# A change to a kernel

A Trainium2 kernel in raw Bass. Each change is traced through the code before it is run; then its result is given, and at the end why.

## The inputs

From the reference program:

~~~python
kernel_name = 'mk_seq_preln_d2_jaxref_r8_9b059a'
~~~

The reference program's inputs, by name, type and shape:

~~~text
L0_attn_x: bfloat16 [1, 2048, 256]
L0_attn_W_qkv: bfloat16 [256, 768]
L0_attn_b_qkv: bfloat16 [768]
L0_attn_W_out: bfloat16 [256, 256]
L0_attn_b_out: bfloat16 [256]
L0_ffn_router_w: float32 [2048, 256]
L0_ffn_router_b: float32 [2048]
L0_ffn_expert_w: float32 [8, 256, 256]
L0_ffn_expert_b: float32 [8, 256]
L1_attn_d_kv_w: float32 [64, 256]
L1_attn_d_kv_b: float32 [64]
L1_attn_u_k_w: float32 [2048, 64]
L1_attn_u_k_b: float32 [2048]
L1_attn_u_v_w: float32 [2048, 64]
L1_attn_u_v_b: float32 [2048]
L1_attn_d_q_w: float32 [64, 256]
L1_attn_d_q_b: float32 [64]
L1_attn_u_q_w: float32 [2048, 64]
L1_attn_u_q_b: float32 [2048]
L1_attn_qr_w: float32 [1024, 64]
L1_attn_qr_b: float32 [1024]
L1_attn_out_w: float32 [256, 2048]
L1_attn_out_b: float32 [256]
L1_ffn_SU_ug: float32 [256]
L1_ffn_SU_dp: float32 [1024]
L1_ffn_Wscale_ug: float32 [2048]
L1_ffn_Wscale_dp: float32 [256]
L1_ffn_W_up: float32 [1024, 256]
L1_ffn_W_gate: float32 [1024, 256]
L1_ffn_W_down: float32 [256, 1024]
~~~

## The kernel

This version passes the check below. Parts that the changes do not touch are left out, as marked.

~~~python
from contextlib import ExitStack
import concourse.bass as bass
from concourse import mybir
F32 = mybir.dt.float32
BF16 = mybir.dt.bfloat16
F32R = mybir.dt.float32r
ACT = mybir.ActivationFunctionType
ALU = mybir.AluOpType
AX_X = mybir.AxisListType.X
P = 128
BANK = 512
EPS = 1e-5
MASKED = -1e30
class Signal:
    def __init__(self, sem):
        self.sem, self.n, self.trip, self.per = sem, 0, None, 0
    def by(self, ins, step=1):
        ins.then_inc(self.sem, step)
        self.n += step
        return self.n
    def lift(self, eng):
        eng.sem_inc(self.sem, 1)
        self.n += 1
    def wait(self, eng, n=None):
        n = self.n if n is None else n
        eng.wait_ge(self.sem, n if self.trip is None else self.trip * self.per + n)
    def enter(self, trip, per):
        self.trip, self.per, self.start = trip, per, self.n
    def leave(self, trips):
        assert self.n - self.start == self.per, (self.n - self.start, self.per)
        self.n, self.trip = self.start + trips * self.per, None
def decoder_two_layers(nc, x_in, wq0, bq0, wk0, bk0, wv, bv, wout, bout, rwT, ewT, eb3, c_pick,
# ... lines 33 to 35 left out
    T, D = x_in.shape[1], x_in.shape[2]
    NT, KD, NB = T // P, D // P, T // BANK
    NH = 16
    HD = 16
    E, O = 8, D
    C = 64
    DH = 128
    INTER = wupT.shape[1]
    NI = INTER // P
    pe, dve, act, pool, sp = nc.tensor, nc.vector, nc.scalar, nc.gpsimd, nc.sync
    top = ExitStack()
    def sb(ctx, name, shape, dt=F32):
        return ctx.enter_context(nc.sbuf_tensor(name, shape, dt))
    def signal(name):
        return Signal(top.enter_context(nc.semaphore(name)))
    with top:
        psS = top.enter_context(nc.psum_tensor("psS", [P, 4 * BANK], F32))
        psT = [top.enter_context(nc.psum_tensor(f"psT{i}", [P, BANK], F32)) for i in range(2)]
        psO = top.enter_context(nc.psum_tensor("psO", [P, BANK], F32))
        psP = top.enter_context(nc.psum_tensor("psP", [P, BANK], F32))
        psTb = [t[:, :].bitcast(BF16) for t in psT]
        s_load0, s_load1, s_load2, s_load3 = (signal(f"s_load{i}") for i in range(4))
        s_store = signal("s_store")
        s_dve = signal("s_dve")
# ... lines 60 to 62 left out
        s_mm = signal("s_mm")
        s_ev = signal("s_ev")
        s_eva = signal("s_eva")
# ... lines 66 to 76 left out
        for sig in (s_sc, s_tr, s_pv):
# ... lines 78 to 80 left out
        def link(ins):
            s_dve.by(ins)
            s_dve.wait(dve)
        def load(sig, dst, src, eng=None):
            sig.by((eng or sp).dma_start(dst, src), 16)
        def broadcast(src):
            return src.partition_broadcast(P)
        ident = sb(top, "ident", [P, P])
        identb = sb(top, "identb", [P, P], BF16)
        x2 = sb(top, "x2", [P, NT, D])
# ... lines 91 to 93 left out
        load(s_load0, ident[:, :], c_ident)
        def layernorm(x, h):
            for t in range(NT):
                ins = dve.bn_stats(stats[:, t, :], x[:, t, :])
            link(ins)
            for t in range(NT):
                ins = dve.bn_aggr(mv[:, t, :], stats[:, t, :])
            link(ins)
            s_ln.by(dve.tensor_scalar(rstd[:, :], mv[:, :, 1], EPS, None, ALU.add))
            s_ln.wait(act)
            s_sq.by(act.activation(rstd[:, :], rstd[:, :], ACT.Sqrt))
            s_sq.wait(dve)
            link(dve.reciprocal(rstd[:, :], rstd[:, :]))
            for t in range(NT):
                s_h.by(dve.tensor_scalar(h[:, t, :], x[:, t, :], mv[:, t, 0:1], rstd[:, t:t + 1],
                                         ALU.subtract, ALU.mult))
        def to_features(h, hT, idn, dt):
            per = 4 if dt == F32 else 8
            first = s_h.n - NT
            jobs = [(t, k) for k in range(KD) for t in range(NT)]
            freed = [(s_ev, s_ev.n), (s_eva, s_eva.n)]
            for g in range(len(jobs) // per):
                bank = psT[g % 2][:, :] if dt == F32 else psTb[g % 2]
                freed[g % 2][0].wait(pe, freed[g % 2][1])
                for n, (t, k) in enumerate(jobs[g * per:(g + 1) * per]):
                    s_h.wait(pe, first + t + 1)
                    ins = pe.transpose(bank[:, n * P:(n + 1) * P], h[:, t, k * P:(k + 1) * P], idn)
                s_mm.by(ins)
                t0, k0 = jobs[g * per]
                dst = hT[:, k0, t0 * P:(t0 + per) * P]
                if g % 2:
                    s_mm.wait(act)
                    freed[1] = (s_eva, s_eva.by(act.copy(dst, bank[:, 0:per * P])))
                else:
                    s_mm.wait(dve)
                    freed[0] = (s_ev, s_ev.by(dve.tensor_copy(dst, bank[:, 0:per * P])))
            s_eva.wait(pe)
            s_ev.wait(pe)
        first_layer = ExitStack()
        pmax = sb(top, "pmax", [P, 4])
# ... lines 134 to 137 left out
        EO = E * O
# ... lines 139 to 142 left out
        with ExitStack() as L:
# ... lines 144 to 147 left out
            PAIRS, W = NH // 2, HD + 1
            wq_s, wk_s = (sb(L, f"{n}_s", [P, KD, PAIRS + 1, P], BF16) for n in ("wq", "wk"))
            bq_b, bk_b = (sb(L, f"{n}_b", [P, PAIRS + 1], BF16) for n in ("bq", "bk"))
            bq_f, bk_f = (sb(L, f"{n}_f", [P, PAIRS + 1]) for n in ("bq", "bk"))
# ... lines 152 to 174 left out
            N = ExitStack()
# ... lines 176 to 183 left out
            def round_part(s):
                s_load1.wait(act)
                s_rest.wait(act)
                rows = [slice(0, 96)] if s == 0 else [slice(32 * q, 32 * q + 32) for q in range(s, 3)]
                for dst, src in [(rw3[s][:, :, :], rf[:, :, :]), (ew3[s][:, :, :], ef[:, :, :]),
                                 *((b3[q, :], bf[q, :]) for q in rows)]:
                    s_cast.by(act.copy(dst, src))
            def take_off(s):
                s_cast.wait(pool)
                rows = slice(0, 96) if s == 0 else slice(64, 96)
                for src, part in ((rf[:, :, :], rw3[s][:, :, :]), (ef[:, :, :], ew3[s][:, :, :]), (bf[rows, :], b3[rows, :])):
                    own_steps()
                    s_rest.by(pool.tensor_tensor(src, src, part, ALU.subtract))
# ... lines 197 to 211 left out
            for t in range(NT):
                bank = (psO, psP)[t % 2]
                s_ev.wait(pe, freed[t % 2])
                for k in range(KD):
                    ins = pe.matmul(bank[:, 0:D], hAT[:, k, t * P:(t + 1) * P], wv_s[:, k, :],
                                    start=(k == 0), stop=(k == KD - 1))
                s_mm.by(ins)
                s_mm.wait(dve)
                freed[t % 2] = s_ev.by(dve.tensor_tensor(vtok[:, t, :, 0:HD], bank[:, 0:D].rearrange("p (h d) -> p h d", d=HD),
                                                         bv_s[:, :].rearrange("p (h d) -> p h d", d=HD), ALU.add))
            s_ev.wait(pe)
            s_ev.wait(pool)
            s_wp = signal("s_wp")
            s_vp = signal("s_vp")
# ... lines 226 to 245 left out
            def own_steps():
                for sig in (s_wp, s_vp, s_sh, s_rest):
                    sig.wait(pool)
            def take_pair(slot):
                s_pq.wait(pool)
                s_qk0.wait(pool)
                flat = lambda a: a.rearrange("p k a n -> p k (a n)")
                for dst, src in ((wq_p[:, :, :], flat(wq_s[:, :, slot, :])), (wk_p[:, :, :], flat(wk_s[:, :, slot, :])),
                                 (b_p[:, 0:1], bq_f[:, slot]), (b_p[:, 1:2], bk_f[:, slot])):
                    own_steps()
                    s_wp.by(pool.tensor_copy(dst, src))
# ... lines 257 to 397 left out
            PT = sb(L, "PT0", [P, 2, 4 * 3 * BANK + 10 * P], BF16)
# ... lines 399 to 405 left out
            with nc.Fori(0, PAIRS // 2) as two:
# ... lines 407 to 410 left out
                for par in range(2):
# ... lines 412 to 416 left out
                    def ahead():
                        yield from maxima(3, par, 0, 1 - par)
                        for c in range(3):
                            yield from maxima(c, 1 - par, c + 1, 1 - par)
# ... lines 421 to 423 left out
                    for c in range(4):
                        for h in range(2):
                            for q, _ in enumerate(exponentials0(par, c, h, u)):
# ... lines 427 to 429 left out
                                if q >= 1:
                                    next(waiting, None)
                                next(steps, None)
                                if q == 2 * c + 1:
# ... lines 434 to 445 left out
            for k in range(KD):
                for g in range(NT // 8):
                    s_ev.wait(pe)
                    for m in range(8):
                        ins = pe.transpose(psTb[0][:, m * P:(m + 1) * P], ctx0[:, g * 8 + m, k * P:(k + 1) * P], identb[:, :])
                    s_mm.by(ins)
                    s_mm.wait(dve)
                    s_ev.by(dve.tensor_copy(ctx0T[:, k, g * 8 * P:(g + 1) * 8 * P], psTb[0]))
            s_ev.wait(pe)
            freed = [s_ev.n] * 2
            for t in range(NT):
                bank = (psO, psP)[t % 2]
                s_ev.wait(pe, freed[t % 2])
                for k in range(KD):
                    ins = pe.matmul(bank[:, 0:D], ctx0T[:, k, t * P:(t + 1) * P], wout_s[:, k, :],
                                    start=(k == 0), stop=(k == KD - 1))
                s_mm.by(ins)
                s_mm.wait(dve)
                link(dve.tensor_tensor(x2[:, t, :], bank[:, 0:D], bout_s[:, :], ALU.add))
                freed[t % 2] = s_ev.by(dve.tensor_tensor(x1[:, t, :], x2[:, t, :], x1[:, t, :], ALU.add))
            s_ev.wait(dve)
            nc.all_engine_barrier()
        with ExitStack() as L:
# ... lines 469 to 474 left out
            two = sb(L, "two", [P, 2, 2, O])
# ... lines 476 to 486 left out
            to_features(hB, hBT, identb[:, :], BF16)
            def products(bank, t, parts, q, cols):
                for s in range(3):
                    for k in range(KD):
                        pe.matmul(bank, hBT[:, k, t * P:(t + 1) * P], parts[s][:, k, cols],
                                  start=(s == 0 and k == 0), stop=False)
                return pe.matmul(bank, pick[:, q, :], b3[:, cols], start=False, stop=True)
            def logits(t):
                s_lc.wait(pe)
                for j in range(4):
                    s_lg.by(products(psS[:, j * BANK:(j + 1) * BANK], t, rw3, 0, slice(j * BANK, (j + 1) * BANK)))
            def take_logits(t):
                if t >= 2:
                    s_e2.wait(act, 2 * (t - 1))
                    s_gap.wait(act, t - 1)
                for j in range(4):
                    s_lg.wait(act, 4 * t + j + 1)
                    s_lc.by(act.copy(Lg[:, t % 2, 2 * j:2 * j + 2, :],
                                     psS[:, j * BANK:(j + 1) * BANK].rearrange("p (e o) -> p e o", o=O)))
            def experts(t):
                s_mix.wait(pe)
                s_xs.wait(pe)
                for j, bank in enumerate((psT[0], psT[1], psO, psP)):
                    s_ex.by(products(bank[:, :], t, ew3, 1, slice(j * BANK, (j + 1) * BANK)))
            def best_pairs(t):
                Lt = Lg[:, t % 2, :, :]
                s_lc.wait(dve, 4 * t + 4)
                dve.tensor_tensor(hi4[:, :, :], Lt[:, 0:4, :], Lt[:, 4:8, :], ALU.max)
                link(dve.tensor_tensor(lo4[:, :, :], Lt[:, 0:4, :], Lt[:, 4:8, :], ALU.min))
                dve.tensor_tensor(tmp[:, :, :], hi4[:, 0:2, :], hi4[:, 2:4, :], ALU.min)
                link(dve.tensor_tensor(lo4[:, 0:2, :], lo4[:, 0:2, :], lo4[:, 2:4, :], ALU.max))
            def best_two(t):
# ... lines 519 to 526 left out
                s_sig.wait(dve)
                s_gap.by(dve.tensor_tensor(gap[:, :], best, second, ALU.subtract))
                s_gap.wait(act)
                act.activation(w12[:, b, 0, :], gap[:, :], ACT.Tanh, scale=0.5)
                s_sig.by(act.activation(w12[:, b, 1, :], gap[:, :], ACT.Sigmoid, scale=-1.0))
                s_gap.wait(pool)
                s_e2.wait(pool)
# ... lines 534 to 536 left out
                for m in range(2):
                    s_e2.wait(pool)
                    s_e2.by(pool.tensor_tensor(sel[:, b, :, m, :], Lg[:, b, :, :],
                                               two[:, b, m:m + 1, :].broadcast_to([P, E, O]), ALU.subtract))
            def weigh(t):
                b = t % 2
                s_sig.wait(dve)
                s_e2.wait(dve)
                for m in range(2):
                    ins = dve.scalar_tensor_tensor(out=sel[:, b, :, m, :], in0=sel[:, b, :, m, :], scalar=0.0,
                                                   in1=w12[:, b, m:m + 1, :].broadcast_to([P, E, O]), op0=ALU.is_ge, op1=ALU.mult)
                s_mu.by(ins)
                s_mu.wait(act)
                s_mix.wait(act)
                for e in range(E):
                    weights = sel[:, b, e, :, :].rearrange("p s o -> p (s o)")
                    s_cs.by(act.activation(weights, weights, ACT.Copy, accum_out=csum[:, b, e:e + 1]))
            def combine(t):
                b = t % 2
                s_cs.wait(dve)
                for e in range(E // 2):
                    s_ex.wait(dve, 4 * t + e // 2 + 1)
                    prev = x1[:, t, :] if e == 0 else x2[:, t, :]
                    ins = dve.scalar_tensor_tensor(out=x2[:, t, :], in0=psT[e // 2][:, (e % 2) * O:(e % 2 + 1) * O],
                                                   scalar=csum[:, b, e:e + 1], in1=prev, op0=ALU.mult, op1=ALU.add)
                    if e < E // 2 - 1:
                        link(ins)
                s_mp.wait(act)
                s_cs.wait(act)
                for e in range(E // 2, E):
                    bank = (psO, psP)[e // 2 - 2]
                    s_ex.wait(act, 4 * t + e // 2 + 1)
                    s_xs.by(act.activation(scaled[:, e - E // 2, :], bank[:, (e % 2) * O:(e % 2 + 1) * O], ACT.Copy,
                                           scale=csum[:, b, e:e + 1]))
                s_mix.by(ins)
                s_mix.wait(pool)
                for e in range(E // 2):
                    s_xs.wait(pool, 4 * t + e + 1)
                    s_mp.wait(pool)
                    s_e2.wait(pool)
                    s_mp.by(pool.tensor_tensor(x2[:, t, :], x2[:, t, :], scaled[:, e, :], ALU.add))
            logits(0)
            take_logits(0)
# ... lines 580 to 582 left out
                if t >= 1:
                    experts(t - 1)
                    weigh(t - 1)
                if t + 1 < NT:
                    logits(t + 1)
                if t < NT:
                    best_two(t)
                if t >= 1:
                    combine(t - 1)
                if t + 1 < NT:
                    take_logits(t + 1)
            s_mp.wait(dve)
            s_mix.wait(dve)
            nc.all_engine_barrier()
        first_layer.close()
        with ExitStack() as L:
            SLOTS = NH + 1
            SCALE = float(DH + C) ** -0.5
            latent, rotary = slice(C, 2 * C), slice(0, C)
            lat_hi = sb(L, "lat_hi", [P, T], F32R)
            lat_lo = sb(L, "lat_lo", [P, T], F32R)
            kv_both = sb(L, "kv_both", [P, NT, 2 * C], F32R)
            BT = sb(L, "BT", [P, SLOTS, D])
            fold_hi = sb(L, "fold_hi", [C, SLOTS, C], F32R)
            fold_lo = sb(L, "fold_lo", [C, SLOTS, C], F32R)
            beta = sb(L, "beta", [P, SLOTS])
            qr_hi = [sb(L, f"qr_hi{r}", [P, SLOTS, C], F32R) for r in range(2)]
            qr_lo = [sb(L, f"qr_lo{r}", [P, SLOTS, C], F32R) for r in range(2)]
            br = [sb(L, f"br{r}", [P, SLOTS]) for r in range(2)]
            trig = sb(L, "trig", [P, 2, T])
            for half in (rotary, latent):
                load(s_load3, trig[half, :, :], c_trig.rearrange("r p n -> p r n"))
            for r, src in enumerate((br1, br2)):
                for half in (rotary, latent):
                    load(s_load3, br[r][half, 0:NH], src)
            with ExitStack() as N:
                outw_s = sb(N, "outw_s", [P, NH, D])
                uv_s = sb(N, "uv_s", [P, NH, C])
                buv_s = sb(N, "buv_s", [P, NH])
                outb_s = sb(N, "outb_s", [P, D])
                blat_s = sb(N, "blat_s", [P, 1])
                dlat_s = sb(N, "dlat_s", [P, KD, P])
                load(s_load2, dlat_s[:, :, :], dlatT.rearrange("(k p) n -> p k n", p=P))
                load(s_load2, blat_s[:, :], blat)
                load(s_load2, outw_s[:, :, :], outwT.rearrange("(h p) n -> p h n", p=P))
                load(s_load2, uv_s[:, :, :], uv.rearrange("(h p) n -> p h n", p=P))
                load(s_load2, buv_s[:, :], buv)
                load(s_load2, outb_s[:, :], broadcast(outb))
                s_load2.wait(pe)
                s_load2.wait(dve)
                hC = sb(N, "hC", [P, NT, D])
                hCT = sb(N, "hCT", [P, KD, T])
                latf_s = sb(N, "latf", [P, T])
                latf = latf_s[:, :]
                layernorm(x2, hC)
                to_features(hC, hCT, ident[:, :], F32)
                for j in range(NB):
                    for k in range(KD):
                        ins = pe.matmul(psS[:, j * BANK:(j + 1) * BANK], dlat_s[:, k, :], hCT[:, k, j * BANK:(j + 1) * BANK],
                                        start=(k == 0), stop=(k == KD - 1))
                s_mm.by(ins)
                s_mm.wait(dve)
                link(dve.tensor_scalar(latf, psS[:, :], blat_s[:, 0:1], None, ALU.add))
                link(dve.tensor_copy(lat_hi[:, :], latf))
                link(dve.tensor_tensor(lat_lo[:, :], latf, lat_hi[:, :].bitcast(F32), ALU.subtract))
                s_dve.wait(pe)
                for g in range(NT // 4):
                    s_ev.wait(pe)
                    for m in range(4):
                        ins = pe.transpose(psT[0][:, m * P:(m + 1) * P], latf[:, (4 * g + m) * P:(4 * g + m + 1) * P], ident[:, :])
                    s_mm.by(ins)
                    s_mm.wait(dve)
                    kv = psT[0][:, :].rearrange("p (m c) -> p m c", c=P)[:, :, C:2 * C]
                    link(dve.tensor_copy(kv_both[:, 4 * g:4 * g + 4, 0:C], kv))
                    s_ev.by(dve.tensor_tensor(kv_both[:, 4 * g:4 * g + 4, C:2 * C], kv,
                                              kv_both[:, 4 * g:4 * g + 4, 0:C].bitcast(F32), ALU.subtract))
                for h in range(NH):
                    s_ev.wait(pe)
                    s_mm.by(pe.matmul(psO[0:C, 0:D], uv_s[:, h, :], outw_s[:, h, :], start=True, stop=True))
                    s_mm.wait(dve)
                    dve.tensor_copy(BT[0:C, h + 1, :], psO[0:C, 0:D])
                    s_ev.by(dve.tensor_copy(BT[C:2 * C, h + 1, :], psO[0:C, 0:D]))
                link(dve.memset(BT[:, 0, :], 0.0))
                for h in range(NH):
                    ins = pe.matmul(psP[:, 0:D], buv_s[:, h:h + 1].broadcast_to([P, P]), outw_s[:, h, :],
                                    start=(h == 0), stop=(h == NH - 1))
                s_mm.by(ins)
                s_mm.wait(dve)
                link(dve.tensor_tensor(outb_s[:, :], psP[:, 0:D], outb_s[:, :], ALU.add))
                for t in range(NT):
                    ins = dve.tensor_tensor(x2[:, t, :], x2[:, t, :], outb_s[:, :], ALU.add)
                link(ins)
                nc.all_engine_barrier()
            qk_hi = [sb(L, f"qk_hi{b}", [P, 2, T], F32R) for b in range(2)]
            qk_lo = [sb(L, f"qk_lo{b}", [P, 2, T], F32R) for b in range(2)]
            with ExitStack() as N:
                uq_s = sb(N, "uq_s", [P, NH, C])
                uk_s = sb(N, "uk_s", [P, NH, C])
                bq_s = sb(N, "bq_s", [P, NH])
                qr_s = [sb(N, f"qr_s{r}", [P, NH, C]) for r in range(2)]
                load(s_load3, uq_s[:, :, :], uq.rearrange("(h p) n -> p h n", p=P))
                load(s_load3, uk_s[:, :, :], uk.rearrange("(h p) n -> p h n", p=P))
                load(s_load3, bq_s[:, :], bq)
                for r, src in enumerate((qr1T, qr2T)):
                    for half in (rotary, latent):
                        load(s_load3, qr_s[r][half, :, :], src)
                s_load3.wait(pe)
                s_load3.wait(dve)
                for r in range(2):
                    dve.tensor_scalar(qr_s[r][rotary, :, :], qr_s[r][rotary, :, :], SCALE, None, ALU.mult)
                    link(dve.tensor_scalar(br[r][rotary, 0:NH], br[r][rotary, 0:NH], SCALE, None, ALU.mult))
                    link(dve.tensor_copy(qr_hi[r][:, 0:NH, :], qr_s[r][:, :, :]))
                    link(dve.tensor_tensor(qr_lo[r][:, 0:NH, :], qr_s[r][:, :, :], qr_hi[r][:, 0:NH, :].bitcast(F32), ALU.subtract))
                for g in range(2):
                    bank = psT[g]
                    for m in range(8):
                        ins = pe.matmul(bank[0:C, m * C:(m + 1) * C], uq_s[:, 8 * g + m, :], uk_s[:, 8 * g + m, :],
                                        start=True, stop=True)
                    s_mm.by(ins)
                    s_mm.wait(dve)
                    heads = slice(8 * g, 8 * g + 8)
                    src = bank[0:C, :].rearrange("p (h c) -> p h c", c=C)
                    link(dve.tensor_copy(fold_hi[:, heads, :], src))
                    link(dve.tensor_tensor(fold_lo[:, heads, :], src, fold_hi[:, heads, :].bitcast(F32), ALU.subtract))
                for h in range(NH):
                    ins = pe.matmul(psP[0:C, h:h + 1], uk_s[:, h, :], bq_s[:, h:h + 1], start=True, stop=True)
                s_mm.by(ins)
                s_mm.wait(dve)
                link(dve.memset(beta[:, :], 0.0))
                link(dve.tensor_copy(beta[latent, 0:NH], psP[0:C, 0:NH]))
                link(dve.tensor_scalar(beta[latent, 0:NH], beta[latent, 0:NH], SCALE, None, ALU.mult))
                for row in (beta, *br):
                    dve.tensor_copy(row[:, NH:SLOTS], row[:, 0:1])
                for w in (fold_hi, fold_lo, *qr_hi, *qr_lo):
                    link(dve.tensor_copy(w[:, NH:SLOTS, :], w[:, 0:1, :].bitcast(F32)))
                for b in range(2):
                    dve.tensor_copy(qk_hi[b][latent, 1, :], lat_hi[latent, :].bitcast(F32))
                    link(dve.tensor_copy(qk_lo[b][latent, 1, :], lat_lo[latent, :].bitcast(F32)))
                nc.all_engine_barrier()
            wr_hi = [sb(L, f"wr_hi{r}", [P, P], F32R) for r in range(2)]
            wr_lo = [sb(L, f"wr_lo{r}", [P, P], F32R) for r in range(2)]
            fh = sb(L, "fh", [C, 2, C], F32R)
            fl = sb(L, "fl", [C, 2, C], F32R)
            rot = [sb(L, f"rot{r}", [P, BANK]) for r in range(2)]
            whole = sb(L, "whole", [P, BANK])
            prob = sb(L, "prob", [P, 2, T])
            probT = sb(L, "probT", [P, NT, 2 * P], F32R)
            beta_h = sb(L, "beta_h", [P, 1])
            cT = sb(L, "cT", [P, P])
            part = sb(L, "part", [P, D])
            s_wt = signal("s_wt")
            s_pj = signal("s_pj")
            s_pd = signal("s_pd")
            s_qk = signal("s_qk")
            s_m0 = signal("s_m0")
            s_hi = signal("s_hi")
            s_lo = signal("s_lo")
            s_rd = signal("s_rd")
            s_ct = signal("s_ct")
            s_op = signal("s_op")
            s_aa = signal("s_aa")
            s_ac = signal("s_ac")
            s_pa = signal("s_pa")
            for w in (*wr_hi, *wr_lo):
                link(dve.tensor_scalar(w[:, :], ident[:, :], 0.0, None, ALU.mult))
            s_dve.wait(pool)
            for sig, eng in ((s_wt, pool), (s_qk, pool), (s_pj, pe), (s_op, pe), (s_pd, dve), (s_m0, dve), (s_hi, act),
                             (s_lo, dve), (s_rd, dve), (s_ct, dve), (s_ac, pool), (s_aa, act), (s_pa, act)):
                sig.lift(eng)
            s_hi.lift(act)
            def take_weights(slot):
# ... lines 754 to 758 left out
                for r in range(2):
                    for w, src in ((wr_hi[r], qr_hi[r]), (wr_lo[r], qr_lo[r])):
                        for rows in (rotary, latent):
                            s_wt.wait(pool)
                            s_wt.by(pool.tensor_copy(w[rows, rows], flat(src[rows, slot, :])))
                for w, src in ((fh, fold_hi), (fl, fold_lo)):
                    s_wt.wait(pool)
                    s_wt.by(pool.tensor_copy(w[:, :, :], src[:, slot, :].broadcast_to([C, 2, C])))
                s_wt.wait(pool)
                s_wt.by(pool.tensor_copy(beta_h[:, :], beta[:, slot]))
            def project(piece, slot, b):
                j, kind = divmod(piece, 3)
                cols = slice(j * BANK, (j + 1) * BANK)
                s_aa.wait(pe)
                s_pa.wait(pe)
                s_pd.wait(pe)
                s_wt.wait(pe)
                if kind < 2:
                    pe.matmul(psP[:, :], wr_lo[kind][:, :], lat_hi[:, cols], start=True, stop=False)
                    pe.matmul(psP[:, :], wr_hi[kind][:, :], lat_lo[:, cols], start=False, stop=False)
                    s_pj.by(pe.matmul(psP[:, :], wr_hi[kind][:, :], lat_hi[:, cols], start=False, stop=True))
                else:
                    pe.matmul(psP[:, :], fl[:, :, :].rearrange("p a n -> p (a n)"), lat_hi[0:C, cols], start=True, stop=False)
                    pe.matmul(psP[:, :], fh[:, :, :].rearrange("p a n -> p (a n)"), lat_lo[0:C, cols], start=False, stop=False)
                    s_pj.by(pe.matmul(psP[:, :], fh[:, :, :].rearrange("p a n -> p (a n)"), lat_hi[0:C, cols], start=False, stop=True))
            def read_piece(piece, slot, b):
                j, kind = divmod(piece, 3)
                cols = slice(j * BANK, (j + 1) * BANK)
                eng = dve if kind < 2 else act
                s_pj.wait(eng)
                s_qk.wait(eng, tok["read"][eng])
                if kind < 2:
                    s_pd.by(dve.scalar_tensor_tensor(out=rot[kind][:, :], in0=psP[:, :], scalar=br[kind][:, slot],
                                                     in1=trig[:, kind, cols], op0=ALU.add, op1=ALU.mult))
                else:
                    s_wt.wait(act)
                    act.activation(whole[latent, :], psP[latent, :], ACT.Identity, bias=beta_h[latent, 0:1], scale=SCALE)
                    s_sc.wait(act)
                    s_pa.by(act.activation(qk_hi[b][latent, 0, cols], psP[latent, :], ACT.Identity, bias=beta_h[latent, 0:1],
                                           scale=SCALE))
                if kind == 0:
                    return
# ... lines 801 to 805 left out
                if kind == 1:
                    for m, rows in enumerate((rotary, latent)):
                        hi, lo = qk_hi[b][rotary, m, cols], qk_lo[b][rotary, m, cols]
                        for dst in (hi, whole[rotary, :]):
# ... lines 810 to 818 left out
            def scores(n, j):
                b, i = (n // NT) % 2, n % NT
                q, k = slice(i * P, (i + 1) * P), slice(j * BANK, (j + 1) * BANK)
                bank = psS[:, j * BANK:(j + 1) * BANK]
                s_exp.wait(pe, tok["exp"][j // 2])
                if i == 0 and j == 0:
                    s_qk.wait(pe)
                pe.matmul(bank, qk_lo[b][:, 0, q], qk_hi[b][:, 1, k], start=True, stop=False)
                pe.matmul(bank, qk_hi[b][:, 0, q], qk_lo[b][:, 1, k], start=False, stop=False)
                s_sc.by(pe.matmul(bank, qk_hi[b][:, 0, q], qk_hi[b][:, 1, k], start=False, stop=True))
            def half_max(n, half):
                s_sc.wait(dve)
                s_m0.by(dve.tensor_reduce(pmax[:, half:half + 1], psS[:, half * 2 * BANK:(half + 1) * 2 * BANK], AX_X, ALU.max))
            def row_max(n):
                s_m0.wait(dve)
                s_exp.wait(dve)
                s_nm.by(dve.tensor_reduce(nmax[:, n % 2:n % 2 + 1], pmax[:, 0:2], AX_X, ALU.max, negate=True))
            def exponentials(n, half):
                p = n % 2
                if half == 0:
                    s_nm.wait(act)
                    s_tr.wait(act, tok["tr"])
                    s_rd.wait(act, tok["rd"])
                cols = slice(half * 2 * BANK, (half + 1) * 2 * BANK)
                tok["exp"][half] = s_exp.by(act.activation(prob[:, p, cols], psS[:, cols], ACT.Exp, bias=nmax[:, p:p + 1],
                                                           scale=1.0, accum_out=den[:, p, half:half + 1]))
            def turn(n, g):
                bank = psT[g % 2][:, :]
                s_exp.wait(pe, tok["exp_now"][g // 2])
                s_lo.wait(pe, tok["lo"][g % 2])
                for m in range(4):
                    ins = pe.transpose(bank[:, m * P:(m + 1) * P], prob[:, n % 2, (4 * g + m) * P:(4 * g + m + 1) * P],
                                       ident[:, :])
                tok["turned"][g] = s_tr.by(ins)
            def high(g):
                s_tr.wait(act, tok["turned"][g])
                s_pv.wait(act, tok["pv"][g])
                tok["hi"][g] = s_hi.by(act.copy(probT[:, 4 * g:4 * g + 4, 0:P],
                                                psT[g % 2][:, :].rearrange("p (m q) -> p m q", q=P)))
            def low(g):
                s_hi.wait(dve, tok["hi"][g])
                src = psT[g % 2][:, :].rearrange("p (m q) -> p m q", q=P)
                tok["lo"][g % 2] = tok["low"][g] = s_lo.by(
                    dve.tensor_tensor(probT[:, 4 * g:4 * g + 4, P:2 * P], src,
                                      probT[:, 4 * g:4 * g + 4, 0:P].bitcast(F32), ALU.subtract))
            def context(g):
                s_lo.wait(pe, tok["low"][g])
                if g == 0:
                    s_ct.wait(pe)
                for m in range(4 * g, 4 * g + 4):
                    ins = pe.matmul(psO[:, 0:2 * P], kv_both[:, m, :], probT[:, m, :], start=(m == 0), stop=(m == NT - 1))
                tok["pv"][g] = s_pv.by(ins)
            def invert(n):
                p = n % 2
                s_exp.wait(dve, tok["exp_now"][1])
                link(dve.reduce_sum(den[:, p, 2:3], den[:, p, 0:2], AX_X))
                tok["rd"] = s_rd.by(dve.reciprocal(rden[:, p:p + 1], den[:, p, 2:3]))
            def take_context():
                s_pv.wait(dve)
                s_op.wait(dve)
                s_ct.by(dve.tensor_reduce(cT[:, :], psO[:, 0:2 * P].rearrange("p (s q) -> p q s", s=2), AX_X, ALU.add))
# ... lines 880 to 894 left out
            def step(n, this, before, nxt):
# ... lines 896 to 919 left out
                high(2)
                if piece is not None:
                    project(piece, nxt, (n // NT + 1) % 2)
                    read_piece(piece, nxt, (n // NT + 1) % 2)
# ... lines 924 to 933 left out
            for piece in range(12):
                project(piece, first, 0)
                read_piece(piece, first, 0)
            for bank in psT:
                s_ct.by(dve.memset(bank[:, :], 0.0))
            for part_of in range(2):
                s_lo.by(dve.tensor_scalar(probT[:, :, part_of * P:(part_of + 1) * P], ident[:, None, :].broadcast_to([P, NT, P]),
                                          0.0, None, ALU.mult))
            s_rd.by(dve.memset(rden[:, :], 0.0))
            s_lo.wait(dve)
# ... lines 944 to 955 left out
            exponentials(0, 1)
            signals = (s_sc, s_exp, s_nm, s_pv, s_dve, s_tr, s_wt, s_pj, s_pd, s_pa, s_qk, s_m0, s_hi, s_lo, s_rd, s_ct,
                       s_op, s_aa, s_ac)
            PER_TILE = {s_sc: NB, s_exp: 2, s_nm: 1, s_pv: 4, s_dve: 1, s_tr: 4, s_m0: 2, s_hi: 4, s_lo: 4, s_rd: 1, s_ct: 1,
                        s_op: 1, s_aa: 1, s_ac: 1}
            PER_HEAD = {s_wt: 11, s_pj: 3 * NB, s_pd: 2 * NB, s_pa: NB, s_qk: 7 * NB}
            with nc.Fori(0, NH // 2) as pair:
                for sig in signals:
                    sig.enter(pair, 2 * NT * PER_TILE[sig] if sig in PER_TILE else 2 * PER_HEAD[sig])
                for n in range(2 * NT):
                    slot = [bass.ds(pair * 2 + n // NT + more, 1) for more in range(2)]
                    step(n, before=slot[0], this=slot[1], nxt=slot[1])
                for sig in signals:
                    sig.leave(NH // 2)
            tok["hi"] = [0, 0, s_hi.n - 1, s_hi.n]
            low(2)
            low(3)
            context(2)
            context(3)
            take_context()
            output(2 * NT - 1, slice(NH, NH + 1))
            s_ac.wait(dve)
            nc.all_engine_barrier()
        with ExitStack() as L:
            hD = sb(L, "hD", [P, NT, D])
            hDT = sb(L, "hDT", [P, KD, T])
            had = sb(L, "had", [P, 2, P])
            wug = sb(L, "wug", [P, 2, KD, INTER])
            wdn = sb(L, "wdn", [P, NI, D])
            wugH = sb(L, "wugH", [P, 2, KD, INTER])
            wdnH = sb(L, "wdnH", [P, NI, D])
            su1 = sb(L, "su1", [P, KD])
            su2 = sb(L, "su2", [P, NI])
            wsc = sb(L, "wsc", [P, 2, NI])
            wsd = sb(L, "wsd", [P, D])
            y = sb(L, "y", [P, NI, BANK])
            sg = sb(L, "sg", [P, 2, BANK])
            ot = sb(L, "ot", [P, 2, D])
            s_load4 = signal("s_load4")
            load(s_load4, had[:, :, :], c_had.rearrange("s p n -> p s n"))
            for u, w in enumerate((wupT, wgateT)):
                load(s_load4, wug[:, u, :, :], w.rearrange("(k p) n -> p k n", p=P))
            load(s_load4, wdn[:, :, :], wdownT.rearrange("(k p) n -> p k n", p=P))
            load(s_load4, su1[:, :], su_ug)
            load(s_load4, su2[:, :], su_dp)
            load(s_load4, wsc[:, :, :], ws_ug)
            load(s_load4, wsd[:, :], broadcast(ws_dp))
            s_load4.wait(pe)
            s_load4.wait(dve)
            s_load4.wait(act)
            link(dve.tensor_scalar(wsd[:, :], wsd[:, :], float(INTER) ** -0.5, None, ALU.mult))
            def minus(a, b):
                return bin(a & b).count("1") % 2
            for u in range(2):
                for k in range(KD):
                    for c in range(INTER // BANK):
                        s_ev.wait(pe)
                        cols = slice(c * BANK, (c + 1) * BANK)
                        for g in range(KD):
                            ins = pe.matmul(psO[:, :], had[:, minus(k, g), :], wug[:, u, g, cols], start=(g == 0), stop=(g == KD - 1))
                        s_mm.by(ins)
                        s_mm.wait(dve)
                        s_ev.by(dve.tensor_scalar(wugH[:, u, k, cols], psO[:, :], su1[:, k:k + 1], float(D) ** -0.5,
                                                  ALU.mult, ALU.mult))
            for i in range(NI):
                s_ev.wait(pe)
                for g in range(NI):
                    ins = pe.matmul(psO[:, 0:D], had[:, minus(i, g), :], wdn[:, g, :], start=(g == 0), stop=(g == NI - 1))
                s_mm.by(ins)
                s_mm.wait(dve)
                s_ev.by(dve.scalar_tensor_tensor(out=wdnH[:, i, :], in0=psO[:, 0:D], scalar=su2[:, i:i + 1], in1=wsd[:, :],
                                                 op0=ALU.mult, op1=ALU.mult))
            layernorm(x2, hD)
            to_features(hD, hDT, ident[:, :], F32)
            for c in range(NB):
                toks = slice(c * BANK, (c + 1) * BANK)
                for m in range(NI):
                    b = m % 2
                    up, gate = psS[:, (2 * b) * BANK:(2 * b + 1) * BANK], psS[:, (2 * b + 1) * BANK:(2 * b + 2) * BANK]
                    s_lc.wait(pe, max(s_lc.n - 1, 0))
                    for u, bank in enumerate((up, gate)):
                        for k in range(KD):
                            ins = pe.matmul(bank, wugH[:, u, k, m * P:(m + 1) * P], hDT[:, k, toks],
                                            start=(k == 0), stop=(k == KD - 1))
                    s_lg.by(ins)
                    s_lg.wait(act)
                    s_lc.wait(act, max(s_lc.n - 1, 0))
                    s_sig.by(act.activation(sg[:, b, :], gate, ACT.Silu, scale=wsc[:, 1, m:m + 1]))
                    s_sig.wait(dve)
                    if m == 0:
                        s_ex.wait(dve)
                    s_lc.by(dve.scalar_tensor_tensor(out=y[:, m, :], in0=up, scalar=wsc[:, 0, m:m + 1], in1=sg[:, b, :],
                                                     op0=ALU.mult, op1=ALU.mult))
                s_lc.wait(pe)
                for q in range(BANK // P):
                    t = c * (BANK // P) + q
                    bank = (psO, psP)[t % 2]
                    s_mix.wait(pe, max(s_mix.n - 1, 0))
                    for m in range(NI):
                        ins = pe.matmul(bank[:, 0:D], y[:, m, q * P:(q + 1) * P], wdnH[:, m, :], start=(m == 0), stop=(m == NI - 1))
                    s_ex.by(ins)
                    s_ex.wait(dve)
                    if t >= 2:
                        s_store.wait(dve)
                    s_mix.by(dve.tensor_tensor(ot[:, t % 2, :], bank[:, 0:D], x2[:, t, :], ALU.add))
                    s_mix.wait(sp)
                    s_store.by(sp.dma_start(out[0, t * P:(t + 1) * P, :], ot[:, t % 2, :]), 16)
            s_store.wait(sp)
def kernel(**inputs):
    import numpy as np
    import concourse.bacc as bacc
    from concourse.bass_utils import run_bass_kernel_spmd as run
    a = {k: np.asarray(v) for k, v in inputs.items()}
    T, D = a["L0_attn_x"].shape[1:]
    NH, HD, C, DH, E = 16, 16, 64, 128, 8
# ... lines 1071 to 1074 left out
    for name, w, b1 in (("q", W[:, 0:D], b[0:D]), ("k", W[:, D:2 * D], b[D:2 * D])):
        cols = np.zeros((D, NH // 2, 2, 64), w.dtype)
        cols[..., 0:HD] = w.reshape(D, NH // 2, 2, HD)
        rows = np.zeros((NH // 2, 2, 64), w.dtype)
        rows[..., 0:HD] = b1.reshape(NH // 2, 2, HD)
        if name == "k":
            rows[..., 32:36] = 1
        lay["w" + name] = cols.reshape(D, NH // 2, P)[:, pairs]
        lay["b" + name + "0"] = rows.reshape(NH // 2, P)[pairs].T
    lay["wv"], lay["bv"] = W[:, 2 * D:], b[2 * D:]
# ... lines 1085 to 1087 left out
    both = np.zeros((3, 32, E * D), np.float32)
# ... lines 1089 to 1095 left out
    lay["blat"] = np.concatenate([a["L1_attn_d_q_b"], a["L1_attn_d_kv_b"]]).reshape(2 * C, 1)
    lay["uq"], lay["uk"] = a["L1_attn_u_q_w"], a["L1_attn_u_k_w"]
    lay["bq"] = a["L1_attn_u_q_b"].reshape(NH, DH).T
    lay["uv"], lay["buv"] = a["L1_attn_u_v_w"], a["L1_attn_u_v_b"].reshape(NH, DH).T
    qr = a["L1_attn_qr_w"].reshape(NH, C // 2, 2, C)
    qb = a["L1_attn_qr_b"].reshape(NH, C // 2, 2)
    even_odd = qr.transpose(3, 0, 2, 1)
    lay["qr1T"] = even_odd.reshape(C, NH, C)
    lay["qr2T"] = even_odd[:, :, ::-1].reshape(C, NH, C)
    eo = qb.transpose(2, 1, 0)
    lay["br1"], lay["br2"] = eo.reshape(C, NH), eo[::-1].reshape(C, NH)
    lay["outwT"], lay["outb"] = a["L1_attn_out_w"].T, a["L1_attn_out_b"]
    lay["su_ug"] = a["L1_ffn_SU_ug"].reshape(-1, P).T
# ... lines 1109 to 1112 left out
    lay["wdownT"] = a["L1_ffn_W_down"].T
    lay["ident"] = np.eye(P, dtype=np.float32)
    lay["mask"] = np.triu(np.full((P, P), MASKED, np.float32), 1)
    blocks = np.zeros((2, 64, 4, P), W.dtype)
    blocks[:, 32:36] = np.eye(4)[None, :, :, None]
    lay["blocks"] = blocks.reshape(P, 4, P)
    had = np.ones((1, 1), np.float32)
    while had.shape[0] < P:
        had = np.block([[had, had], [had, -had]]).astype(np.float32)
# ... lines 1122 to 1128 left out
    for name, v in lay.items():
        v = np.ascontiguousarray(v)
        arrays[f"in_{name}"] = v
        args.append(nc.dram_tensor(f"in_{name}", v.shape, mybir.dt.from_np(v.dtype), kind="ExternalInput").ap())
    out = nc.dram_tensor("out_x", (1, T, D), F32, kind="ExternalOutput").ap()
# ... lines 1134 to 1137 left out
~~~

## The check

Each version is built for the chip and then run in the instruction-level simulator with its race detector on. The run must end, and the outputs must be finite and agree with the reference within bounds. A version can fail by a data race, a semaphore race, a deadlock, NaN or inf, wrong values, a read of memory that it has not written, or a refusal by the build. The simulator fills memory that was never written with NaN and refuses most reads of bytes that still belong to an earlier tile.

## Change 1, to the kernel above

~~~diff
--- before.py
+++ after.py
@@ -610,11 +610,6 @@
             qr_lo = [sb(L, f"qr_lo{r}", [P, SLOTS, C], F32R) for r in range(2)]
             br = [sb(L, f"br{r}", [P, SLOTS]) for r in range(2)]
             trig = sb(L, "trig", [P, 2, T])
-            for half in (rotary, latent):
-                load(s_load3, trig[half, :, :], c_trig.rearrange("r p n -> p r n"))
-            for r, src in enumerate((br1, br2)):
-                for half in (rotary, latent):
-                    load(s_load3, br[r][half, 0:NH], src)
             with ExitStack() as N:
                 outw_s = sb(N, "outw_s", [P, NH, D])
                 uv_s = sb(N, "uv_s", [P, NH, C])
@@ -624,17 +619,32 @@
                 dlat_s = sb(N, "dlat_s", [P, KD, P])
                 load(s_load2, dlat_s[:, :, :], dlatT.rearrange("(k p) n -> p k n", p=P))
                 load(s_load2, blat_s[:, :], blat)
+                uq_s = sb(N, "uq_s", [P, NH, C])
+                uk_s = sb(N, "uk_s", [P, NH, C])
+                bq_s = sb(N, "bq_s", [P, NH])
+                qr_s = [sb(N, f"qr_s{r}", [P, NH, C]) for r in range(2)]
+                load(s_load3, uq_s[:, :, :], uq.rearrange("(h p) n -> p h n", p=P))
+                load(s_load3, uk_s[:, :, :], uk.rearrange("(h p) n -> p h n", p=P))
+                load(s_load3, bq_s[:, :], bq)
+                for r, src in enumerate((qr1T, qr2T)):
+                    for half in (rotary, latent):
+                        load(s_load3, qr_s[r][half, :, :], src)
+                for r, src in enumerate((br1, br2)):
+                    for half in (rotary, latent):
+                        load(s_load3, br[r][half, 0:NH], src)
+                for half in (rotary, latent):
+                    load(s_load3, trig[half, :, :], c_trig.rearrange("r p n -> p r n"))
                 load(s_load2, outw_s[:, :, :], outwT.rearrange("(h p) n -> p h n", p=P))
                 load(s_load2, uv_s[:, :, :], uv.rearrange("(h p) n -> p h n", p=P))
                 load(s_load2, buv_s[:, :], buv)
                 load(s_load2, outb_s[:, :], broadcast(outb))
-                s_load2.wait(pe)
-                s_load2.wait(dve)
                 hC = sb(N, "hC", [P, NT, D])
                 hCT = sb(N, "hCT", [P, KD, T])
                 latf_s = sb(N, "latf", [P, T])
                 latf = latf_s[:, :]
                 layernorm(x2, hC)
+                s_load2.wait(pe)
+                s_load2.wait(dve)
                 to_features(hC, hCT, ident[:, :], F32)
                 for j in range(NB):
                     for k in range(KD):
@@ -657,11 +667,12 @@
                     s_ev.by(dve.tensor_tensor(kv_both[:, 4 * g:4 * g + 4, C:2 * C], kv,
                                               kv_both[:, 4 * g:4 * g + 4, 0:C].bitcast(F32), ALU.subtract))
                 for h in range(NH):
-                    s_ev.wait(pe)
-                    s_mm.by(pe.matmul(psO[0:C, 0:D], uv_s[:, h, :], outw_s[:, h, :], start=True, stop=True))
-                    s_mm.wait(dve)
-                    dve.tensor_copy(BT[0:C, h + 1, :], psO[0:C, 0:D])
-                    s_ev.by(dve.tensor_copy(BT[C:2 * C, h + 1, :], psO[0:C, 0:D]))
+                    bank, eng, copy, sig = ((psO, dve, dve.tensor_copy, s_ev), (psT[1], act, act.copy, s_eva))[h % 2]
+                    sig.wait(pe)
+                    s_mm.by(pe.matmul(bank[0:C, 0:D], uv_s[:, h, :], outw_s[:, h, :], start=True, stop=True))
+                    s_mm.wait(eng)
+                    copy(BT[0:C, h + 1, :], bank[0:C, 0:D])
+                    sig.by(copy(BT[C:2 * C, h + 1, :], bank[0:C, 0:D]))
                 link(dve.memset(BT[:, 0, :], 0.0))
                 for h in range(NH):
                     ins = pe.matmul(psP[:, 0:D], buv_s[:, h:h + 1].broadcast_to([P, P]), outw_s[:, h, :],
@@ -672,20 +683,6 @@
                 for t in range(NT):
                     ins = dve.tensor_tensor(x2[:, t, :], x2[:, t, :], outb_s[:, :], ALU.add)
                 link(ins)
-                nc.all_engine_barrier()
-            qk_hi = [sb(L, f"qk_hi{b}", [P, 2, T], F32R) for b in range(2)]
-            qk_lo = [sb(L, f"qk_lo{b}", [P, 2, T], F32R) for b in range(2)]
-            with ExitStack() as N:
-                uq_s = sb(N, "uq_s", [P, NH, C])
-                uk_s = sb(N, "uk_s", [P, NH, C])
-                bq_s = sb(N, "bq_s", [P, NH])
-                qr_s = [sb(N, f"qr_s{r}", [P, NH, C]) for r in range(2)]
-                load(s_load3, uq_s[:, :, :], uq.rearrange("(h p) n -> p h n", p=P))
-                load(s_load3, uk_s[:, :, :], uk.rearrange("(h p) n -> p h n", p=P))
-                load(s_load3, bq_s[:, :], bq)
-                for r, src in enumerate((qr1T, qr2T)):
-                    for half in (rotary, latent):
-                        load(s_load3, qr_s[r][half, :, :], src)
                 s_load3.wait(pe)
                 s_load3.wait(dve)
                 for r in range(2):
@@ -715,10 +712,12 @@
                     dve.tensor_copy(row[:, NH:SLOTS], row[:, 0:1])
                 for w in (fold_hi, fold_lo, *qr_hi, *qr_lo):
                     link(dve.tensor_copy(w[:, NH:SLOTS, :], w[:, 0:1, :].bitcast(F32)))
-                for b in range(2):
-                    dve.tensor_copy(qk_hi[b][latent, 1, :], lat_hi[latent, :].bitcast(F32))
-                    link(dve.tensor_copy(qk_lo[b][latent, 1, :], lat_lo[latent, :].bitcast(F32)))
                 nc.all_engine_barrier()
+            qk_hi = [sb(L, f"qk_hi{b}", [P, 2, T], F32R) for b in range(2)]
+            qk_lo = [sb(L, f"qk_lo{b}", [P, 2, T], F32R) for b in range(2)]
+            for b in range(2):
+                dve.tensor_copy(qk_hi[b][latent, 1, :], lat_hi[latent, :].bitcast(F32))
+                link(dve.tensor_copy(qk_lo[b][latent, 1, :], lat_lo[latent, :].bitcast(F32)))
             wr_hi = [sb(L, f"wr_hi{r}", [P, P], F32R) for r in range(2)]
             wr_lo = [sb(L, f"wr_lo{r}", [P, P], F32R) for r in range(2)]
             fh = sb(L, "fh", [C, 2, C], F32R)
@@ -992,6 +991,7 @@
             sg = sb(L, "sg", [P, 2, BANK])
             ot = sb(L, "ot", [P, 2, D])
             s_load4 = signal("s_load4")
+            s_had = signal("s_had")
             load(s_load4, had[:, :, :], c_had.rearrange("s p n -> p s n"))
             for u, w in enumerate((wupT, wgateT)):
                 load(s_load4, wug[:, u, :, :], w.rearrange("(k p) n -> p k n", p=P))
@@ -1000,33 +1000,48 @@
             load(s_load4, su2[:, :], su_dp)
             load(s_load4, wsc[:, :, :], ws_ug)
             load(s_load4, wsd[:, :], broadcast(ws_dp))
+            layernorm(x2, hD)
             s_load4.wait(pe)
             s_load4.wait(dve)
             s_load4.wait(act)
+            s_load4.wait(pool)
+            link(dve.tensor_scalar(su1[:, :], su1[:, :], float(D) ** -0.5, None, ALU.mult))
+            s_dve.wait(act)
             link(dve.tensor_scalar(wsd[:, :], wsd[:, :], float(INTER) ** -0.5, None, ALU.mult))
             def minus(a, b):
                 return bin(a & b).count("1") % 2
+            freed, n = [s_eva.n] * 4, 0
             for u in range(2):
                 for k in range(KD):
                     for c in range(INTER // BANK):
-                        s_ev.wait(pe)
+                        bank = psS[:, (n % 4) * BANK:(n % 4 + 1) * BANK]
+                        s_eva.wait(pe, freed[n % 4])
                         cols = slice(c * BANK, (c + 1) * BANK)
                         for g in range(KD):
-                            ins = pe.matmul(psO[:, :], had[:, minus(k, g), :], wug[:, u, g, cols], start=(g == 0), stop=(g == KD - 1))
+                            ins = pe.matmul(bank, had[:, minus(k, g), :], wug[:, u, g, cols], start=(g == 0), stop=(g == KD - 1))
                         s_mm.by(ins)
-                        s_mm.wait(dve)
-                        s_ev.by(dve.tensor_scalar(wugH[:, u, k, cols], psO[:, :], su1[:, k:k + 1], float(D) ** -0.5,
-                                                  ALU.mult, ALU.mult))
+                        s_mm.wait(act)
+                        freed[n % 4] = s_eva.by(act.activation(wugH[:, u, k, cols], bank, ACT.Copy, scale=su1[:, k:k + 1]))
+                        n += 1
+            src, dst, h = wdn, wdnH, 1
+            while h < NI:
+                a, o = (w[:, :, :].rearrange("p (b two h) n -> p b two (h n)", two=2, h=h) for w in (src, dst))
+                for side, op in enumerate((ALU.add, ALU.subtract)):
+                    s_had.wait(pool)
+                    s_had.by(pool.tensor_tensor(o[:, :, side, :], a[:, :, 0, :], a[:, :, 1, :], op))
+                src, dst, h = dst, src, 2 * h
+            to_features(hD, hDT, ident[:, :], F32)
+            s_had.wait(pe)
+            freed = [s_ev.n] * 2
             for i in range(NI):
-                s_ev.wait(pe)
-                for g in range(NI):
-                    ins = pe.matmul(psO[:, 0:D], had[:, minus(i, g), :], wdn[:, g, :], start=(g == 0), stop=(g == NI - 1))
-                s_mm.by(ins)
+                bank = (psO, psP)[i % 2]
+                s_ev.wait(pe, freed[i % 2])
+                s_mm.by(pe.matmul(bank[:, 0:D], had[:, 0, :], src[:, i, :], start=True, stop=True))
                 s_mm.wait(dve)
-                s_ev.by(dve.scalar_tensor_tensor(out=wdnH[:, i, :], in0=psO[:, 0:D], scalar=su2[:, i:i + 1], in1=wsd[:, :],
-                                                 op0=ALU.mult, op1=ALU.mult))
-            layernorm(x2, hD)
-            to_features(hD, hDT, ident[:, :], F32)
+                freed[i % 2] = s_ev.by(dve.scalar_tensor_tensor(out=dst[:, i, :], in0=bank[:, 0:D], scalar=su2[:, i:i + 1],
+                                                                in1=wsd[:, :], op0=ALU.mult, op1=ALU.mult))
+            wdnH = dst
+            s_ev.wait(pe)
             for c in range(NB):
                 toks = slice(c * BANK, (c + 1) * BANK)
                 for m in range(NI):
~~~

### Trace

1. The hunks in order.
 - (a) The `s_load3` loads of `trig` and `br` move down.
 - (b) `uq_s`, `uk_s`, `bq_s`, `qr_s` and their loads move into the first `N` scope. `s_load2.wait(pe)` and `s_load2.wait(dve)` move behind `layernorm(x2, hC)`.
 - (c) The `BT` loop alternates psO/DVE/`s_ev` with psT[1]/ACT/`s_eva`.
 - (d) An `all_engine_barrier` and the second scope's head go away, so the folding code follows the x2 bias directly.
 - (e) `qk_hi`, `qk_lo` and their latent copies move behind the closing barrier.
 - (f) In the last phase `layernorm(x2, hD)` moves up, `su1` is prescaled, and the up/gate Hadamard uses four psS banks and ACT.
 - (g) The down Hadamard becomes Pool butterflies on `wdn`/`wdnH` with `s_had`, then one matmul per `i` into psO/psP.

2. Sizes: psS has 4 banks and `NB = T // BANK`. `lat_hi[:, cols]` for 12 pieces of `3 * NB` gives NB = 4, so T = 2048 and NT = 16. `rearrange("p (h d)")` with NH·HD gives D = 256 and KD = 2.

3. Hunk (b), space. The enlarged `N` holds about 80 KiB: outw 16, uv 4, uq 4, uk 4, qr 8, hC 16, hCT 16, latf 8, dlat 1, outb 1 and small rows. The four qk buffers (64 KiB) are allocated only after `N` closes, and L before them holds about 85 KiB. Together with x2 at 16 KiB this is well below the 208 KiB usable size, apart from unseen small top buffers.

4. Hunks (a) and (b), waits. Does anything read a loaded buffer before its wait? `layernorm` reads x2, stats and mv only. The first `dlat_s` read is the PE matmul after `to_features`, behind `s_load2.wait(pe)`. `blat_s` and `outb_s` are read on DVE behind `s_load2.wait(dve)`. `qr_s`, `br`, `uq_s`, `uk_s` and `bq_s` are read behind `s_load3.wait(pe)` and `s_load3.wait(dve)`, which carry the full total because every load was counted before. Load order inside the total does not matter.

5. Hunk (c), first trips. h = 0: PE waits `s_ev`, writes psO, and DVE copies twice. h = 1: PE waits `s_eva` as left by `to_features`, writes psT[1], ACT waits `s_mm` and copies twice; the second copy increments `s_eva`. h = 3 waits for the h = 1 copies. A middle trip, h = 9, waits for h = 7. psT[1] was last read by ACT in `to_features`, and the latent transposes use psT[0] only. `act.copy` from PSUM to fp32 SBUF is legal: ScalarE reads PSUM.
 The last trip, h = 15, waits for h = 13 on PE; ACT then copies psT[1] and increments `s_eva` to a value, call it F, that PE has not yet waited for.

6. Hunk (d): the removed barrier was the wait that freed every PSUM bank for the folding code. Which PE waits remain after h = 15? In program order PE runs:
 - 16 matmuls into `psP[:, 0:D]` for `buv_s`, then `s_mm.by(ins)`;
 - `s_load3.wait(pe)`;
 - for g = 0, 8 matmuls into psT[0], and for g = 1, 8 matmuls into psT[1], each group ending in `s_mm.by(ins)`;
 - 16 matmuls into `psP[0:C, h:h + 1]`, then `s_mm.by(ins)`.
 All lines of this stretch are printed. The loop `for g in range(2):` has `s_mm.wait(dve)` but no wait on PE.

7. psT[0] at g = 0: its last reader was the DVE `s_ev.by(dve.tensor_tensor(kv_both...))`. The first `s_ev.wait(pe)` of the BT loop covers it, so that bank is ordered.

8. psT[1] at g = 1: its last readers are the two ACT copies of h = 15, announced by `s_eva` = F. No PE wait for F stands between. `s_load3` is raised by DMAs issued long before and proves nothing about ACT. The DVE chain cannot help, since PE waits for no DVE semaphore there either. PE's write to psT[1] and ACT's read of it are therefore unordered, on the same partitions 0 to 63.

9. psP: DVE reads it in `link(dve.tensor_tensor(outb_s[:, :], psP[:, 0:D], outb_s[:, :], ALU.add))`. `link` raises `s_dve` and waits for it on DVE only. PE later writes `psP[0:C, h:h + 1]` for the beta row.
 Could some other wait order this? PE's only wait between is `s_load3`. After the g loop PE goes straight to the psP matmuls, not waiting for the fold copies. So a second unordered pair exists, DVE read against PE write in one bank and quadrant. The Trainium skill's PSUM page says TensorE writing a bank and quadrant while VectorE or ScalarE reads it is a hardware collision, without arbitration. Issue order on PE gives nothing across engines, because the engines run independently and meet only through semaphores.

10. Hunk (e): the qk buffers take the freed `N` bytes behind `nc.all_engine_barrier()`. The copies read `lat_hi` and `lat_lo`, written by linked DVE work. `s_dve.wait(pool)` and the later `s_qk` path follow; take_weights and parts of read_piece are left out and not guessed at.

11. Hunk (f): first trips wait on `s_eva.n`, the four psS banks cycle, and n = 4 waits for n = 0's ACT read. `su1` is prescaled under `link`, then `s_dve.wait(act)` orders the scale operand. psS's earlier readers are behind the phase barrier. These close.

12. Hunk (g): Pool waits `s_load4`, and each butterfly waits for the full `s_had`, so ping-pong reads and overwrites are ordered; operands are all SBUF, as Pool requires. PE waits `s_had` before `src`; DVE writes `dst` after `s_mm`, which follows that. `freed` protects psO and psP, and the final `s_ev.wait(pe)` guards `wdnH = dst`. Signs match: add and subtract at bit h is (−1)^popcount(i&g). No fault.

13. Weighing: steps 8 and 9 leave missing edges whatever the schedule: PE has no wait that implies either read finished. An order-based race detector should report one of them, on psT[1] or psP. Values may still come out right in the simulator's timing, but the check has the detector on. Nothing earlier in the program fails, so a data race is the forecast.

Verdict before the run: it fails with a data race (chance of passing: 4 in 100).

### Result

The version failed with a data race.

~~~text
PsumBankConflict: PSUM bank conflict (core 0): PE WRITE(psT1) and the earlier Activation READ(psT1) both use PSUM bank 5, partitions 0-31, and nothing orders them: the earlier instruction is Activation instruction #826 and engine PE is only synchronized with Activation instructions through #824.
Prior Instruction I-7897 : ACT TensorCopy out=[dt.float32@BT_set+282624:[[4352, 64], [1, 256]]] in=[dt.float32@psT1_set:[[512, 64], [1, 256]]]  update:S[s_eva]++1
Current Instruction I-7965 :  PE Matmult out=[dt.float32@psT1_set:[[512, 64], [1, 64]]] in=[dt.float32@uk_s_set+512:[[1024, 128], [1, 64]], dt.float32@uq_s_set+512:[[1024, 128], [1, 64]]] start_tensor_calc=True stop_tensor_calc=True tile_size=(128, 64) tile_position=(0, 0) 
~~~

## Trying a fix

Step 8 found it: #826 is the second copy of h = 15 (BT offset 282624 = 64 * 4352 + 16 * 256), PE is synchronized only through #824, and uk_s offset 512 = 8 * 64 marks g = 1, m = 0. Step 9's psP pair needs its own wait.

~~~diff
--- before.py
+++ after.py
@@ -686,4 +686,6 @@
                 s_load3.wait(pe)
                 s_load3.wait(dve)
+                s_eva.wait(pe)
+                s_dve.wait(pe)
                 for r in range(2):
                     dve.tensor_scalar(qr_s[r][rotary, :, :], qr_s[r][rotary, :, :], SCALE, None, ALU.mult)
~~~

PE now waits for the last ACT copy out of psT[1] and for the linked DVE read of psP before any folding matmul. Both counts are already issued by work that needs only earlier PE results, so no cycle arises. No space or semaphore is added. The remaining risk is a hidden fault in left-out lines or in the rewritten last phase, whose printed waits appear to close. Chance of passing: 90 in 100.

The patched version passed the check.

The run confirms that the two waits together suffice; neither was tested alone, and the patched version was not run on a chip. It cures the fault. `s_dve.wait(pe)` asks for more than `psP` needs: all folding matmuls also await the linked `x2` bias adds, though only the last group writes `psP`. The forecast's "needs only earlier PE results" is false: the counted DVE work also needs loads behind `s_load2.wait(dve)`.

## Why change 1 failed

The deciding rule is on the Trainium skill's PSUM page: engines must be kept apart by bank and quadrant, and hardware does not arbitrate. Before the change the `BT` loop left `psT[1]` alone, and `nc.all_engine_barrier()` ordered all earlier reads, that of `psP` included, before the folding matmuls. A chip lacks the same wait; that page says overlap raises `PSUM_COLLISION` and that colliding readers mostly get wrong data. Whether the two overlap in time there is not known.

The trace in hindsight. Steps 6 and 8 decided it. The second pair, of step 9 on `psP`, was not reported; the patched version orders it with `s_dve.wait(pe)` before the folding matmuls. Step 10 left `take_weights` and `read_piece` unjudged. Two statements were inexact without bearing on the verdict: step 4 omits `rstd`, which `layernorm` also reads after writing it itself, and step 10 calls `take_weights` left out where only its first lines are.

The passing run, with its detector on, also met no fault in the loads, the moved `qk` buffers or the butterflies of steps 3, 4, 10 and 12.

To carry over. When a change removes an all-engine barrier or moves PSUM evacuation to another engine, list for each bank the last access by each other engine, and find the wait, or chain of waits, that orders it before the bank's next matmul.
